# A change to a kernel

A Trainium2 kernel in raw Bass. Each change is traced through the code before it is run; then its result is given, and at the end why.

## The inputs

The reference program's inputs, by name, type and shape:

~~~text
L0_attn_x: float32 [2, 1024, 128]
L0_attn_Wq: float32 [128, 128]
L0_attn_Wk: float32 [128, 128]
L0_attn_Wv: float32 [128, 128]
L0_attn_q_gamma: float32 [8]
L0_attn_q_beta: float32 [8]
L0_attn_k_gamma: float32 [8]
L0_attn_k_beta: float32 [8]
L0_attn_Wo: float32 [128, 128]
L0_attn_bo: float32 [128]
L0_ffn_gate_w: float32 [16, 128]
L0_ffn_gate_b: float32 [16]
L0_ffn_We1: float32 [16, 128, 64]
L0_ffn_be1: float32 [16, 64]
L0_ffn_We2: float32 [16, 64, 128]
L0_ffn_be2: float32 [16, 128]
L0_ffn_We3: float32 [16, 128, 64]
L0_ffn_be3: float32 [16, 64]
L0_ffn_ws1: float32 [128, 128]
L0_ffn_bs1: float32 [128]
L0_ffn_ws2: float32 [128, 128]
L0_ffn_bs2: float32 [128]
L0_ffn_ws3: float32 [128, 128]
L0_ffn_bs3: float32 [128]
~~~

## The kernel

This version passes the check below. Parts that the changes do not touch are left out, as marked.

~~~python
from contextlib import ExitStack
import numpy as np
import concourse.bass as bass
from concourse import mybir
F32 = mybir.dt.float32
BF16 = mybir.dt.bfloat16
I32 = mybir.dt.int32
ALU = mybir.AluOpType
ACT = mybir.ActivationFunctionType
AX = mybir.AxisListType
P = 128
B, S, D = 2, 1024, 128
H, HD = 16, 8
E, INTER, NGRP = 16, 64, 4
CH = 512
NX = B * S // CH
TPC = CH // P
KT = S // P
G = 4
NG = H // G
NA = NX * NG
PAIRS = E // 2
UNITS = PAIRS + 1
# ... lines 24 to 28 left out
KR = 8 * len(TERMS_Q)
KM = KR + 2
VC = 16
MASKED = -1e30
RSQRT_SEED = 0x5F3759DF
TWO_ONES = float(np.array([0x3F803F80], np.uint32).view(np.float32)[0])
ST_RING, P_RING, MAX_RING, MOE_RING = 3, 12, 2, 3
ST_BANK, ACC_BANK, MAX_BANK, WORK_BANK, Y_BANK = 0, 3, 4, 6, 7
def bursts_of(c):
    out = [[([(j, kt, 0, CH, 0)], None) for j in range(G)] for kt in range(4 * c)]
    out.append([([(j, 4 * c, 0, CH, 0)], slice(0, 1)) for j in range(G)])
    out.append([([(j, 4 * c + 1, 0, 384, 128), (j, 4 * c + 3, 384, 128, 384)], slice(0, 4, 3)) for j in range(G)])
    out.append([([(j, 4 * c + 2, 0, 256, 256), (j + 2, 4 * c + 2, 256, 256, 256)], slice(0, 4, 2)) for j in range(2)])
    return out
def max_units_of(c):
    units = [("full", qt, [j], 512) for qt in range(TPC) for j in range(G)] if c else []
    for qt in range(TPC):
        keys = P * (qt + 1)
# ... lines 47 to 176 stand in the diff
    return sum(FILLS_READ[FILLS[n][0]][1] == reader for n in range(upto))
def layer_kernel(nc, x, Wq, Wk, Wv, q_gamma, q_beta, k_gamma, k_beta, Wo, bo, gate_w, gate_b,
                 We1, be1, We2, be2, We3, be3, ws1, bs1, ws2, bs2, ws3, bs3,
                 c_ident, c_center, c_causal, c_rope, c_rank, out):
    x_v = x.rearrange("b (h t p) d -> (b h) p t d", p=P, t=TPC)
    out_v = out.rearrange("b (h t p) d -> (b h) p t d", p=P, t=TPC)
    combine_dram = nc.dram_tensor("combine_scratch", [NX, E, CH], F32, kind="Internal").ap()
    with ExitStack() as ctx:
        def sb(name, shape, dt=F32):
            return ctx.enter_context(nc.sbuf_tensor(name, shape, dt))
# ... lines 187 to 189 left out
        ident = sb("ident", [P, P])
# ... lines 191 to 194 left out
        rope = sb("rope", [P, KT, 2, HD])
# ... lines 196 to 200 left out
        gb = sb("gb", [P, 4, HD])
        gb_rot = sb("gb_rot", [P, 4, HD])
        g_cos = sb("g_cos", [P, 2, KT, HD])
        g_sin = sb("g_sin", [P, 2, KT, HD])
        g_add = sb("g_add", [P, 2, KT, HD])
        g_tmp = sb("g_tmp", [P, 2, KT, HD])
# ... lines 207 to 224 left out
        qk = sb("qk", [P, 2, TPC, H, HD])
# ... lines 226 to 234 left out
        k_st = sb("k_st", [P, B, H // 2, S], BF16)
        v_ones = sb("v_ones", [P, B, KT, H, VC])
# ... lines 237 to 241 left out
        probs = sb("probs", [P, P_RING, CH])
# ... lines 243 to 246 left out
        x2T = sb("x2T", [P, 2, CH])
# ... lines 248 to 259 left out
        ld_x = [sem(f"ld_x{i}") for i in range(NX)]
        ld_attn = sem("ld_attn")
        ld_rope = sem("ld_rope")
# ... lines 263 to 273 left out
        exp_done = sem("exp_done")
        o_ready = sem("o_ready")
        work_read_act = sem("work_read_act")
        part_hi = sem("part_hi")
        part_mid = sem("part_mid")
        gate_exp = sem("gate_exp")
        act_u = sem("act_u")
        act_t = sem("act_t")
        v_set = sem("v_set")
        k_set = sem("k_set")
        masked = sem("masked")
# ... lines 285 to 290 left out
        tables_ready = sem("tables_ready")
        rope_a = sem("rope_a")
        chain = sem("chain")
        max_free = sem("max_free")
        work_read_dve = sem("work_read_dve")
# ... lines 296 to 300 left out
        h_ready = sem("h_ready")
        h_used = sem("h_used")
        out_ready = sem("out_ready")
        N_ATTN, N_ROPE, N_MOE = 7, 6, 15
        def bank(n):
# ... lines 306 to 312 left out
        def _(sp):
            for w, dst in ((Wq, 0), (Wk, 1), (Wv, 2), (Wo, 3)):
                sp.dma_start(w_raw[:, dst, :], w).then_inc(ld_attn, 16)
            sp.dma_start(ident[:, :], c_ident).then_inc(ld_attn, 16)
            sp.dma_start(center[:, :], c_center).then_inc(ld_attn, 16)
            sp.dma_start(gate_raw[:, :], gate_w).then_inc(ld_attn, 16)
            sp.dma_start(rope[:, :, :, :], c_rope).then_inc(ld_rope, 16)
            for n, v in enumerate((q_gamma, q_beta, k_gamma, k_beta)):
                sp.dma_start(gb[:, n, :], v.partition_broadcast(P)).then_inc(ld_rope, 16)
            sp.dma_start(bo_b[:, :], bo.partition_broadcast(P)).then_inc(ld_rope, 16)
            for i in range(1, NX):
                sp.dma_start(xs[:, i, :, :], x_v[i]).then_inc(ld_x[i], 16)
            sp.dma_start(causal[:, :], c_causal).then_inc(ld_moe, 16)
            sp.dma_start(rank[:, :], c_rank).then_inc(ld_moe, 16)
            sp.dma_start(gate_bb[:, :], gate_b.partition_broadcast(P)).then_inc(ld_moe, 16)
            for w, dst, shared in ((We1, w1, ws1), (We3, w3, ws3)):
                sp.dma_start(dst[:, 0:PAIRS, :].rearrange("d p (e i) -> d (p e) i", e=2),
                             w.rearrange("e d i -> d e i")).then_inc(ld_moe, 16)
                sp.dma_start(dst[:, PAIRS, :], shared).then_inc(ld_moe, 16)
            sp.dma_start(w2[:, 0:PAIRS, :], We2.rearrange("(p e) i d -> (e i) p d", e=2)).then_inc(ld_moe, 16)
            sp.dma_start(w2[:, PAIRS, :], ws2).then_inc(ld_moe, 16)
            for v, dst, shared in ((be1, b1, bs1), (be3, b3, bs3)):
                sp.dma_start(dst[:, 0:PAIRS], v.rearrange("(p e) i -> (e i) p", e=2),
                             allow_slow_non_contiguous=True).then_inc(ld_moe, 16)
# ... lines 337 to 348 stand in the diff
                        sp.wait_ge(parts_lo, 2 * x + which + 1)
                    for t in [t for t, p in enumerate(terms) if p == part]:
                        for par in range(2):
                            rows = slice(64 * par + 8 * t, 64 * par + 8 * t + 8)
# ... lines 353 to 395 stand in the diff
                w = fill("weights", 0)
                pe.wait_ge(ld_attn, 16 * N_ATTN)
                pe.matmul(w[:, 0:P], w_raw[:, 0, :], center[:, :], start=True, stop=True)
                pe.matmul(w[:, P:2 * P], w_raw[:, 1, :], center[:, :], start=True, stop=True)
                pe.transpose(w[:, 2 * P:3 * P], w_raw[:, 2, :], ident[:, :]).then_inc(work_full, 1)
            def weights2():
                w = fill("weights2", 0)
                pe.transpose(w[:, 0:P], w_raw[:, 3, :], ident[:, :])
                pe.transpose(w[:, P:P + E], gate_raw[:, :], ident[0:E, 0:E]).then_inc(work_full, 1)
            def turn(kind, arg, src, tiles=TPC):
                w = fill(kind, arg)
                for t in range(tiles):
                    last = pe.transpose(w[:, t * P:(t + 1) * P], src(t), ident[:, :])
                last.then_inc(work_full, 1)
            def qkv(tile):
                x, t = tile // TPC, tile % TPC
                w = fill("qkv", tile)
                if tile == 0:
                    pe.wait_ge(work_read_act, 1)
                pe.wait_ge(work_read_act, frees("act", FILL["xT", x] + 1))
                pe.matmul(w[:, 0:3 * P], xnT[:, t * P:(t + 1) * P], w_qkv[:, :], start=True, stop=True
                          ).then_inc(work_full, 1)
            def maxima(a, u):
                x, g = a // NG, a % NG
                b, c = x // 2, x % 2
                n = MAXES[a, u]
                what, qt, heads, keys = max_units_of(c)[u]
# ... lines 423 to 430 stand in the diff
                    for y in range(2 * b, x + 1):
                        pe.wait_ge(stacked[y], 16 * 24)
                if what == "diag":
                    nh = len(heads)
                    v = w[:, 0:nh * keys].rearrange("p (h k) -> p h k", h=nh)[:, :, keys - P:keys]
                    pe.matmul(v, ident_bf[:, :], causal_bf[:, :].unsqueeze(1).broadcast_to([P, nh, P]),
                              start=True, stop=False, skip_group_check=True)
                k0 = c * CH if what == "diag" else 0
                for i, j in enumerate(heads):
                    par, m = j % 2, 2 * g + j // 2
                    q0 = qt * P
                    last = pe.matmul(w[:, i * keys:(i + 1) * keys], q_st[64 * par:64 * par + KR, x % 2, m, q0:q0 + P],
                                     k_st[64 * par:64 * par + KR, b, m, k0:k0 + keys],
                                     start=(what == "full"), stop=True, skip_group_check=True)
                last.then_inc(max_full, 1)
            def max_turn(a):
# ... lines 447 to 449 left out
                for qt in range(TPC):
                    src = negmax[:, 2 * qt:2 * qt + 2, :, :].rearrange("p a r m -> p (a r m)")
                    last = pe.transpose(wb[0:8, qt * P:(qt + 1) * P], src, ident_bf[:, :])
                last.then_inc(work_full, 1)
            def scores(s, i):
# ... lines 455 to 463 left out
                for j, kt, col, cols, q0 in bursts_of(c)[k][i][0]:
                    par, m = j % 2, 2 * g + j // 2
                    last = pe.matmul(w[:, col:col + cols], k_st[64 * par:64 * par + KM, b, m, kt * P:(kt + 1) * P],
# ... lines 467 to 469 left out
            def pv(s):
# ... lines 471 to 479 left out
                todo = [(r, n) for i, (regions, _) in enumerate(bursts_of(c)[k]) for n in [BANKS[s, i]] for r in regions]
                todo.sort(key=lambda rn: (rn[0][1], rn[0][0]))
                for (j, kt, col, cols, q0), n in todo:
                    last = pe.matmul(acc[32 * j:32 * j + VC, q0:q0 + cols], v_ones[:, b, kt, G * g + j, :],
# ... lines 484 to 507 left out
            def moe(x, n):
                if n == 0 and x == 0:
                    pe.wait_ge(ld_moe, 16 * N_MOE)
                half, u = unit(n)
                w = fill("moe", (x, n))
                rhs = x2T[:, x % 2, half * HALF:(half + 1) * HALF]
                pe.matmul(w[:, 0:HALF], w1[:, u, :], rhs, start=True, stop=True)
                pe.matmul(w[:, HALF:CH], w3[:, u, :], rhs, start=True, stop=True).then_inc(work_full, 1)
# ... lines 516 to 578 left out
        def _(act):
            act.dma_start(xs[:, 0, :, :], x_v[0]).then_inc(ld_x[0], 16)
            def exp(s, i):
                n = BANKS[s, i]
                act.wait_ge(scores_full, n + 1)
                if n >= P_RING:
                    old = next(q for q in range(len(BURSTS)) if BANKS_TO[q] > n - P_RING)
# ... lines 586 to 591 left out
            def qkv(tile):
                x, t = tile // TPC, tile % TPC
                b, kt = x // 2, tile % KT
                act.wait_ge(work_full, turned("qkv", tile))
                w = wbank("qkv", tile)
# ... lines 597 to 605 left out
            def leading_part(kind, x):
                which = int(kind == "kT")
# ... lines 608 to 611 left out
            def moe(x, n):
                at, u = 2 * UNITS * x + n, unit(n)[1]
                act.wait_ge(work_full, turned("moe", (x, n)))
                if x == 0 and n == 0:
                    act.wait_ge(consts, 2)
                if at >= MOE_RING:
                    act.wait_ge(h_used, at - MOE_RING + 1)
                act.activation(mu[:, at % MOE_RING, :], wbank("moe", (x, n))[:, 0:HALF], ACT.Identity,
                               bias=b1h[:, u:u + 1], scale=0.5).then_inc(act_u, 1)
                act.wait_ge(act_u, at + 1)
                act.activation(mt[:, at % MOE_RING, :], mu[:, at % MOE_RING, :], ACT.Tanh).then_inc(act_t, 1)
            def leave(a):
                act.wait_ge(pv_done, max(s for s, (q, _) in enumerate(BURSTS) if q == a) + 1)
                if a >= 1:
                    act.wait_ge(work_full, turned("oT", a - 1))
                act.copy(o_raw[:, :], bank(ACC_BANK)).then_inc(o_ready, 1)
            for kind, arg in SCHEDULE:
                if kind == "weights_read":
                    keep("weights", arg, w_qkv[:, :], 3 * P)
                elif kind == "weights2_read":
                    keep("weights2", arg, w_o[:, :], P + E)
                elif kind == "xT_read":
                    keep("xT", arg, xnT[:, :], CH)
                elif kind == "qkv_read":
# ... lines 636 to 642 stand in the diff
                elif kind == "onT_read":
# ... lines 644 to 650 stand in the diff
                    moe(*arg)
        @block.gpsimd
        def _(pool):
            links = [0]
            def link(ins):
# ... lines 656 to 665 stand in the diff
                    pool.wait_ge(tables_ready, 1)
                pool.wait_ge(rope_a, x + 1)
                for w in range(2):
                    for tab, src, op in ((g_cos, sq, ALU.mult), (g_add, qk, ALU.add)):
                        t = tab[:, w, 4 * c:4 * c + 4, :].unsqueeze(2).broadcast_to([P, TPC, H, HD])
                        last = pool.tensor_tensor(qk[:, w, :, :, :], src[:, w, :, :, :], t, op)
                        if op == ALU.mult:
                            link(last)
                last.then_inc(rope_direct_ready, 1)
            def lower_parts(kind, x):
                which = int(kind == "kT")
                pool.wait_ge(part_mid, 2 * x + which + 1)
# ... lines 678 to 708 stand in the diff
                        pool.wait_ge(ld_combine, 32 * (x + 1))
                    pool.wait_ge(h_ready, at + 1)
                    if at >= MOE_RING:
                        pool.wait_ge(y_done, at - MOE_RING + 1)
                    pool.tensor_tensor(mhc[:, at % MOE_RING, :], mh[:, at % MOE_RING, :],
                                       comb_b[:, u, half * HALF:(half + 1) * HALF], ALU.mult).then_inc(weighted, 1)
        @block.vector
        def _(dve):
            links = [0]
            def link(ins):
                links[0] += 1
                ins.then_inc(chain, 1)
                dve.wait_ge(chain, links[0])
            def rsqrt(out, v, n):
# ... lines 723 to 725 left out
                for step in range(3):
                    link(dve.scalar_tensor_tensor(out=half, in0=y, scalar=-0.5, in1=y, op0=ALU.mult, op1=ALU.mult))
                    link(dve.tensor_tensor(sq_v, half, v, ALU.mult))
                    last = dve.scalar_tensor_tensor(out=(y if step < 2 else out), in0=sq_v, scalar=1.5, in1=y,
                                                    op0=ALU.add, op1=ALU.mult)
                    link(last)
            def norm(kind, x):
                for t in range(TPC):
                    last = dve.bn_stats(stats[:, t, :], xs[:, x, t, :])
                link(last)
                for t in range(TPC):
                    last = dve.bn_aggr(mv[:, t, :], stats[:, t, :])
                link(last)
                link(dve.tensor_scalar(rstd[:, :], mv[:, :, 1], EPS, None, ALU.add))
                rsqrt(rstd[:, :], rstd[:, :], TPC)
                dst, ready = (xn, xn_ready) if kind == "norm" else (xn2, xn2_ready)
                if x >= 1:
                    dve.wait_ge(work_full, turned("xT" if kind == "norm" else "x2T", x - 1))
                for t in range(TPC):
                    last = dve.tensor_scalar(dst[:, t, :], xs[:, x, t, :], mv[:, t, 0:1], rstd[:, t:t + 1],
                                             ALU.subtract, ALU.mult)
                last.then_inc(ready, 1)
# ... lines 748 to 812 left out
                dve.tensor_copy(maxT[:, a % 2, :], wbank("mturn", a).bitcast(BF16)[0:8, 0:CH]).then_inc(work_read_dve, 1)
# ... lines 814 to 842 left out
            def route1(x):
# ... lines 844 to 854 left out
            def route2(x):
# ... lines 856 to 861 left out
            def route3(x):
                two_largest(lg[:, 5, :, :], rank[:, :].unsqueeze(1).broadcast_to([P, TPC, E]), E,
                            [lg[:, 6 + i, :, :] for i in range(4)], (red[:, 5, :], red[:, 6, :]), lg[:, 10, :, :])
                dve.tensor_tensor(lg[:, 11, :, :], lg[:, 2, :, :], lg[:, 10, :, :], ALU.mult).then_inc(comb_ready, 1)
            def combine_rows(x):
                dve.wait_ge(work_full, turned("cT", x))
                if x >= 1:
                    dve.wait_ge(st_combine, 16 * x)
                    dve.wait_ge(y_done, 2 * UNITS * x)
                dve.tensor_copy(combT[0:E, :], wbank("cT", x)[0:E, :]).then_inc(work_read_dve, 1)
            def moe(x, n):
                at, u = 2 * UNITS * x + n, unit(n)[1]
                dve.wait_ge(act_t, at + 1)
                if at >= 1:
                    dve.wait_ge(h_ready, at)
                dve.scalar_tensor_tensor(out=mw[:, :], in0=mt[:, at % MOE_RING, :], scalar=1.0, in1=mu[:, at % MOE_RING, :],
                                         op0=ALU.add, op1=ALU.mult).then_inc(h_used, 1)
                dve.wait_ge(h_used, at + 1)
                if at >= MOE_RING:
                    dve.wait_ge(y_done, at - MOE_RING + 1)
# ... lines 882 to 904 stand in the diff
                    dve.wait_ge(work_read_dve, frees("dve", turned("proj", arg)))
                    norm(kind, arg)
                elif kind == "headsum":
                    head_sums(arg)
                elif kind == "headrstd":
                    head_rstd(arg)
                elif kind == "headscale":
                    head_scale(arg)
                elif kind == "rope":
                    rope_rotated(arg)
                elif kind == "rope_sum":
                    rope_sum(arg)
                elif kind in ("qT_rest", "kT_rest"):
                    remainder(kind[:2], arg)
                    if kind == "kT_rest" and arg == 0:
                        dve.wait_ge(ld_moe, 16 * N_MOE)
                        dve.wait_ge(ld_attn, 16 * N_ATTN)
# ... lines 922 to 928 stand in the diff
                elif kind == "mcopy":
                    max_copy(arg)
                elif kind == "oT_read":
                    normalise(arg)
                elif kind == "proj_read":
                    dve.wait_ge(work_full, turned("proj", arg))
                    dve.wait_ge(xbo_ready, arg + 1)
                    dve.tensor_tensor(xs[:, arg, :, :], wbank("proj", arg).rearrange("p (t d) -> p t d", t=TPC),
                                      xs[:, arg, :, :], ALU.add).then_inc(work_read_dve, 1)
                elif kind == "gate_read":
                    router(arg)
                elif kind == "route1":
# ... lines 941 to 958 left out
def shape_constants():
    f = np.float32
    ident = np.eye(P, dtype=f)
# ... lines 962 to 968 left out
    rope = np.stack([cos, sin], axis=1).reshape(KT, P, 2, HD).transpose(1, 0, 2, 3)
    rank = np.broadcast_to(np.arange(E, 0, -1, dtype=f), (P, E))
    return {"c_ident": ident, "c_center": center, "c_causal": causal, "c_rope": rope, "c_rank": rank}
def kernel(**inputs):
# ... lines 973 to 977 left out
    for name, a in given.items():
        a = np.ascontiguousarray(a)
        arrays["in_" + name] = a
        args.append(nc.dram_tensor("in_" + name, a.shape, mybir.dt.from_np(a.dtype), kind="ExternalInput").ap())
# ... lines 982 to 985 left out
~~~

## The check

Each version is built for the chip and then run in the instruction-level simulator with its race detector on. The run must end, and the outputs must be finite and agree with the reference within bounds. A version can fail by a data race, a semaphore race, a deadlock, NaN or inf, wrong values, a read of memory that it has not written, or a refusal by the build. The simulator fills memory that was never written with NaN and refuses most reads of bytes that still belong to an earlier tile.

## Change 1, to the kernel above

~~~diff
--- before.py
+++ after.py
@@ -47,130 +47,237 @@
         for j in range(2):
             units += [("diag", qt, [j, j + 2], keys)] if qt < 2 else [("diag", qt, [j], keys), ("diag", qt, [j + 2], keys)]
     return units
+def unit(n):
+    return n // UNITS, (n % UNITS + PAIRS) % UNITS
 FILLS_READ = {"weights": ("weights_read", "act"), "weights2": ("weights2_read", "act"), "xT": ("xT_read", "act"),
               "qkv": ("qkv_read", "act"), "qT": ("qT_rest", "dve"), "kT": ("kT_rest", "dve"),
               "mturn": ("mcopy", "dve"), "oT": ("oT_read", "dve"), "onT": ("onT_read", "act"),
               "proj": ("proj_read", "dve"), "x2T": ("x2T_read", "act"), "gate": ("gate_read", "dve"),
               "cT": ("cT_read", "dve"), "moe": ("moe_dve", "experts")}
-READ_STAGES = {stage for stage, _ in FILLS_READ.values()}
-def stages(names, arg):
-    return [(name, arg) for name in names.split()]
-def prep(x):
-    tiles = [TPC * x + t for t in range(TPC)]
-    return (stages("norm xT xT_read", x) + [stage for t in tiles for stage in stages("qkv qkv_read", t)]
-            + stages("headsum headrstd headscale rope rope_sum qT qT_lead qT_rest kT kT_lead kT_rest", x))
-def epilogue(x):
-    return stages("onT onT_read proj proj_read norm2 x2T x2T_read gate gate_read route1 route2 route3 cT cT_read", x)
-def moe(x):
-    out = []
-    for n in range(2 * UNITS + 1):
-        if n < 2 * UNITS:
-            out.append(("moe", (x, n)))
-        if n >= 1:
-            out.append(("moe_y", (x, n - 1)))
-        if n < 2 * UNITS:
-            out += stages("moe_act moe_dve", (x, n))
-    return out + [("final", x)]
+READS = {stage: reader for stage, reader in FILLS_READ.values()}
+LENGTHS = {
+    "pe": {"weights": .8, "weights2": .3, "xT": .44, "qkv": .65, "qT": .44, "kT": .44, "scores": .22, "mturn": .25,
+           "pv": .92, "oT": .44, "onT": .44, "proj": .87, "x2T": .44, "gate": .87, "cT": .44, "moe": .86,
+           "moe_y": .45, "max": .25},
+    "act": {"weights_read": .4, "weights2_read": .2, "xT_read": .5, "qkv_read": .85, "qT_lead": .5, "kT_lead": .5,
+            "exp": .49, "leave": .5, "onT_read": .5, "x2T_read": .5, "gate_exp": .2, "moe_act": .75},
+    "dve": {"norm": 2.6, "tables": 2.0, "headsum": 1.2, "headrstd": 3.2, "headscale": 1.2, "rope": 1.6,
+            "rope_sum": 1.5, "qT_rest": 1.1, "kT_rest": 1.1, "maxred": .6, "mneg": .4, "mcopy": .6, "oT_read": .65,
+            "proj_read": .6, "norm2": 2.6, "gate_read": .4, "route1": 1.2, "route2": 1.8, "route3": 2.0,
+            "cT_read": .6, "moe_dve": .8, "final": .6},
+    "pool": {"ones": 5.2, "xbo": 1.3, "rope_pool": 4.9, "qT_low": 1.2, "kT_low": 1.2, "mask": .35, "weight": .75},
+    "sp": {"stack": .6, "mrow": .2, "cstore": .1, "cload": .2, "store": .1},
+}
+ENGINE = {kind: engine for engine, kinds in LENGTHS.items() for kind in kinds}
+DMA_DONE = {"stack": 9.5, "mrow": 3.2, "cstore": 2.3, "cload": 6.0, "store": 3.0}
+SIGNAL = 0.12
 def plan():
     bursts = [(a, k) for a in range(NA) for k in range(len(bursts_of(a // NG % 2)))]
     first = {a: min(s for s, (q, _) in enumerate(bursts) if q == a) for a in range(NA)}
-    last_burst = len(bursts)
-    first[NA] = last_burst
-    order, banks, unread = [], {}, {}
-    def emit(stage, rotate=False):
-        kind, arg = stage
+    first[NA] = len(bursts)
+    banks = [(s, i) for s, (a, k) in enumerate(bursts) for i in range(len(bursts_of(a // NG % 2)[k]))]
+    units = [(a, u) for a in range(NA) for u in range(len(max_units_of(a // NG % 2)))]
+    burst_end = {s: max(n for n, (q, _) in enumerate(banks) if q == s) for s in range(len(bursts))}
+    needs, urgency = {}, {}
+    def add(kind, arg, key, *after):
+        assert (kind, arg) not in needs
+        needs[kind, arg] = [q for q in after if q is not None]
+        urgency[kind, arg] = key
+    def old(kind, arg, ok):
+        return (kind, arg) if ok else None
+    add("weights", 0, -30)
+    add("weights_read", 0, -30, ("weights", 0))
+    add("weights2", 0, -29)
+    add("weights2_read", 0, -29, ("weights2", 0))
+    add("tables", 0, -20, ("norm", 0))
+    add("ones", 0, -40)
+    add("ones", 1, -12, ("kT_low", 0))
+    def window(lo, hi, what):
+        return {stage: lo + n * (hi - lo) / len(what) for n, stage in enumerate(what)}
+    for x in range(NX):
+        lo, hi = PREP_WINDOWS[x](first)
+        tiles = range(TPC * x, TPC * x + TPC)
+        names = (["norm", "xbo", "xT", "xT_read"] + [n for t in tiles for n in (("qkv", t), ("qkv_read", t))] +
+                 ["headsum", "headrstd", "headscale", "rope_pool", "rope", "rope_sum", "qT", "qT_lead", "qT_rest",
+                  "qT_low", "kT", "kT_lead", "kT_rest", "kT_low"])
+        at = window(lo, hi, names)
+        p = x - 1
+        add("norm", x, at["norm"], old("xT", p, x))
+        add("xbo", x, at["xbo"] + 3, ("norm", x))
+        add("xT", x, at["xT"], ("norm", x), ("weights", 0))
+        add("xT_read", x, at["xT_read"], ("xT", x), old("qkv", TPC * x - 1, x))
+        for t in tiles:
+            add("qkv", t, at["qkv", t], ("xT_read", x), ("weights_read", 0), old("qkv", t - 1, t))
+            add("qkv_read", t, at["qkv_read", t], ("qkv", t), ("ones", x // 2), old("rope_sum", p, x))
+        add("headsum", x, at["headsum"], *[("qkv_read", t) for t in tiles])
+        add("headrstd", x, at["headrstd"], ("headsum", x))
+        add("headscale", x, at["headscale"], ("headrstd", x))
+        add("rope_pool", x, at["rope_pool"], ("headscale", x), ("tables", 0))
+        add("rope", x, at["rope"], ("headscale", x), ("tables", 0))
+        add("rope_sum", x, at["rope_sum"], ("rope", x), ("rope_pool", x), old("kT", p, x))
+        for w, k in enumerate("qk"):
+            add(k + "T", x, at[k + "T"], ("rope_sum", x), old("qT", x, w))
+            add(k + "T_lead", x, at[k + "T_lead"], (k + "T", x), old("stack", (p, 1, 1), x), old("qT_lead", x, w))
+            add(k + "T_rest", x, at[k + "T_rest"], (k + "T_lead", x))
+            add(k + "T_low", x, at[k + "T_low"], (k + "T_rest", x), old("qT_low", x, w))
+            add("stack", (x, w, 0), at[k + "T_lead"], (k + "T_lead", x),
+                ("scores", banks[burst_end[first[NG * (x - 1)] - 1]]) if x >= 2 and w == 0 else None,
+                old("ones", x // 2, w),
+                old("stack", (x, 0, 1), w))
+            add("stack", (x, w, 1), at[k + "T_low"], (k + "T_low", x), ("stack", (x, w, 0)))
+    for n, (a, u) in enumerate(units):
+        x = a // NG
+        lo, hi = (first[a - AHEAD], first[a - AHEAD + 1]) if a >= AHEAD else (-8 + 4 * a, -5 + 4 * a)
+        count = len(max_units_of(x % 2))
+        key = lo + u * (hi - lo) / count
+        add("max", (a, u), key, *[("stack", (y, w, 1)) for y in range(x - x % 2, x + 1) for w in range(2)],
+            old("maxred", units[n - MAX_RING] if n >= MAX_RING else 0, n >= MAX_RING),
+            old("max", units[n - 1], n))
+        add("maxred", (a, u), key, ("max", (a, u)), old("maxred", units[n - 1], n), old("mneg", a - 1, u == 0 and a))
+        if u == count - 1:
+            add("mneg", a, hi, ("maxred", (a, u)), old("mturn", a - 1, a))
+            add("mturn", a, hi, ("mneg", a))
+            add("mcopy", a, hi, ("mturn", a), old("mrow", a - 2, a >= 2))
+            add("mrow", a, hi, ("mcopy", a))
+    for n, (s, i) in enumerate(banks):
+        a, k = bursts[s]
+        prev = banks[n - 1] if n else None
+        reuse = next((q for q in range(len(bursts)) if burst_end[q] >= n - P_RING), None) if n >= P_RING else None
+        add("scores", (s, i), s + i / 4, old("scores", prev, n), old("exp", banks[n - ST_RING] if n >= ST_RING else 0, n >= ST_RING),
+            old("mrow", a, k == 0 and i == 0))
+        add("exp", (s, i), s + i / 4, ("scores", (s, i)), old("exp", prev, n), old("pv", reuse, reuse is not None))
+        if bursts_of(a // NG % 2)[k][i][1] is not None:
+            add("mask", (s, i), s + i / 4, ("exp", (s, i)))
+        if n == burst_end[s]:
+            add("pv", s, s + 0.6, old("pv", s - 1, s), ("exp", (s, i)),
+                *[("mask", (s, j)) for j in range(i + 1) if bursts_of(a // NG % 2)[k][j][1] is not None],
+                old("leave", a - 1, k == 0 and a))
+            if s + 1 == first[a + 1]:
+                add("leave", a, s + 1, ("pv", s), old("oT", a - 1, a))
+                add("oT", a, s + 1, ("leave", a))
+                add("oT_read", a, s + 1, ("oT", a), old("onT", a // NG - 1, a >= NG and a % NG == 0), old("oT_read", a - 1, a))
+    for x in range(NX):
+        lo, hi = EPILOGUE_WINDOWS[x](first)
+        names = ("onT onT_read proj proj_read norm2 x2T x2T_read gate gate_read gate_exp route1 route2 route3 "
+                 "cT cT_read cstore cload").split()
+        at = window(lo, hi, names)
+        chain = {"onT": [("oT_read", NG * x + NG - 1)], "proj": [("weights2_read", 0)], "proj_read": [("xbo", x)],
+                 "norm2": [old("x2T", x - 1, x)], "x2T_read": [old("moe", (x - 2, 2 * UNITS - 1), x >= 2)],
+                 "cT_read": [old("cstore", x - 1, x), old("moe_y", (x - 1, 2 * UNITS - 1), x)],
+                 "cload": [old("weight", (x - 1, 2 * UNITS - 1), x)]}
+        for n, name in enumerate(names):
+            add(name, x, at[name], old(names[n - 1], x, n), *chain.get(name, []))
+        lo, hi = MOE_WINDOWS[x](first)
+        for n in range(2 * UNITS):
+            key = lo + n * (hi - lo) / (2 * UNITS)
+            g = 2 * UNITS * x + n
+            def back(kind, d):
+                return old(kind, divmod(g - d, 2 * UNITS), g >= d)
+            add("moe", (x, n), key, ("x2T_read", x), back("moe", 1))
+            add("moe_act", (x, n), key, ("moe", (x, n)), back("moe_dve", MOE_RING), back("moe_act", 1))
+            add("moe_dve", (x, n), key, ("moe_act", (x, n)), back("moe_y", MOE_RING), back("moe_dve", 1))
+            shared = unit(n)[1] == PAIRS
+            if not shared:
+                add("weight", (x, n), key, ("moe_dve", (x, n)), ("cload", x), back("moe_y", MOE_RING))
+            add("moe_y", (x, n), key, ("moe_dve" if shared else "weight", (x, n)), back("moe_y", 1),
+                old("final", x - 1, n == 0 and x), old("cT_read", x, n == 2 * UNITS - 1))
+        add("final", x, hi, ("moe_y", (x, 2 * UNITS - 1)), old("store", x - 1, x))
+        add("store", x, hi, ("final", x))
+    def length(kind, arg):
+        if kind in ("max", "maxred"):
+            what, _, heads, keys = max_units_of(arg[0] // NG % 2)[arg[1]]
+            cols = len(heads) * keys
+            return cols / 2400 + .07 * (what == "diag") if kind == "max" else cols / 960 + .08
+        if kind == "pv":
+            return .92 if bursts[arg][1] < len(bursts_of(bursts[arg][0] // NG % 2)) - 1 else .5
+        return LENGTHS[ENGINE[kind]][kind]
+    users = {stage: [] for stage in needs}
+    missing, ready_at = {}, {}
+    for stage, after in needs.items():
+        missing[stage] = len(after)
+        for q in after:
+            users[q].append(stage)
+    ready = {engine: [] for engine in LENGTHS}
+    for stage, m in missing.items():
+        ready_at[stage] = {"weights": 8.0, "norm": 5.0}.get(stage[0], 0.0)
+        if not m:
+            ready[ENGINE[stage[0]]].append(stage)
+    free_at = {engine: 0.0 for engine in LENGTHS}
+    order, fills, bank_free = [], {}, {bank: 0.0 for bank in (WORK_BANK, MAX_BANK, MAX_BANK + 1)}
+    unread, pending = {}, {"act": [], "dve": [], "experts": []}
+    maxes = 0
+    def bank_for(kind, now):
         if kind in FILLS_READ:
-            to = (WORK_BANK, MAX_BANK, MAX_BANK + 1)[len(banks) % 3] if rotate else WORK_BANK
-            if to in unread:
-                return False
-            banks[stage] = to
-            unread[to] = (FILLS_READ[kind][0], arg)
-        for to in [to for to, reader in unread.items() if reader == stage]:
-            del unread[to]
-        order.append(stage)
-        return True
-    def emit_all(todo):
-        todo = [list(q) for q in todo]
-        while any(todo):
-            done = [q for q in todo if q and emit(q[0], rotate=True)]
-            assert done
-            for q in done:
-                q.pop(0)
-    x0 = prep(0)
-    q = [stage for stage in x0 if stage[0] in ("qkv", "qkv_read")]
-    at = x0.index(q[0])
-    q = [q[0], q[2], q[1], q[4], q[3], q[6], q[5], q[7]]
-    emit_all([stages("weights weights_read weights2 weights2_read", 0)])
-    emit_all([x0[:at] + q + x0[at + len(q):]])
-    emit_all([prep(1)[:-6]])
-    assert not unread
-    early = len(banks)
-    for a in (0, 1):
-        for stage in [("max", (a, u)) for u in range(len(max_units_of(0)))] + stages("mneg mturn mcopy", a):
-            assert emit(stage)
-    base, start = [], {}
-    for s, (a, k) in enumerate(bursts):
-        start[s] = len(base)
-        ahead = []
-        if a + 2 < NA:
-            n, m = len(max_units_of((a + 2) // NG % 2)), first[a + 1] - first[a]
-            ahead = [("max", (a + 2, u)) for u in range(n * k // m, n * (k + 1) // m)]
-        nb = len(bursts_of(a // NG % 2)[k])
-        for i in range(nb):
-            base.append(("scores", (s, i)))
-            base += ahead[i * len(ahead) // nb:(i + 1) * len(ahead) // nb]
-            if i == 1 and s >= 2:
-                base.append(("pv", s - 2))
-    start[last_burst] = len(base)
-    streams = []
-    def stream(what, lo, hi):
-        lo, hi = start[lo], start[hi]
-        streams.append([(lo + n * (hi - lo) // len(what), stage) for n, stage in enumerate(what)])
-    for a in range(NA - 1):
-        p = base.index(("pv", first[a + 1] - 1)) + 1
-        streams.append([(p, ("leave", a)), (p + 2, ("oT", a)), (p + 4, ("oT_read", a))])
-    for a in range(2, NA):
-        p = base.index(("max", (a, len(max_units_of(a // NG % 2)) - 1))) + 1
-        streams.append([(p, ("mneg", a)), (p + 1, ("mturn", a)), (p + 3, ("mcopy", a))])
-    for what, lo, hi in WINDOWS(first):
-        stream(what, lo, hi)
-    for p, item in enumerate(base):
-        for q in streams:
-            if q and q[0][0] <= p and emit(q[0][1]):
-                q.pop(0)
-        assert emit(item)
-    left = [[stage for _, stage in q] for q in streams if q]
-    for q in left:
-        for stage in q:
-            assert emit(stage)
-    late = len(banks)
-    for stage in [("pv", last_burst - 2), ("pv", last_burst - 1)] + stages("leave oT oT_read", NA - 1):
-        assert emit(stage, rotate=True)
-    e, m = epilogue(NX - 1), moe(NX - 1)
-    at = e.index(("gate_read", NX - 1)) + 1
-    for stage in e[:at]:
-        assert emit(stage, rotate=True)
-    emit_all([e[at:], m])
-    return bursts, order, banks, early, late
-def WINDOWS(first):
-    return [(prep(1)[-6:], 0, first[1]),
-            (prep(2), first[2], first[5]), (prep(3), first[6], first[9]),
-            (epilogue(0), first[4] + 4, first[6]), (moe(0), first[6], first[8] + 2),
-            (epilogue(1), first[8] + 3, first[11]), (moe(1), first[11], first[13] + 4),
-            (epilogue(2), first[12] + 4, first[14]), (moe(2), first[14], first[16])]
-BURSTS, SCHEDULE, FILL_BANKS, EARLY, LATE = plan()
-BANKS = {key: n for n, key in enumerate(arg for kind, arg in SCHEDULE if kind == "scores")}
+            allowed = [WORK_BANK] + ([MAX_BANK, MAX_BANK + 1] if maxes in (0, len(units)) and (
+                not maxes or ("maxred", units[-1]) in done) else [])
+            return next((q for q in allowed if q not in unread and bank_free[q] <= now), None)
+        if kind == "max" and maxes < MAX_RING and MAX_BANK + maxes in unread:
+            return None
+        return 0
+    done, now = {}, 0.0
+    while len(order) < len(needs):
+        progress = False
+        for engine in LENGTHS:
+            if free_at[engine] > now:
+                continue
+            able = []
+            for stage in ready[engine]:
+                kind, arg = stage
+                if ready_at[stage] > now:
+                    continue
+                if kind in READS and pending[READS[kind]][0] != stage:
+                    continue
+                if engine == "pe" and bank_for(kind, now) is None:
+                    continue
+                able.append((urgency[stage], stage[0], str(stage[1]), stage))
+            if not able:
+                continue
+            stage = min(able)[3]
+            kind, arg = stage
+            ready[engine].remove(stage)
+            end = now + length(kind, arg) + .03
+            free_at[engine] = end
+            order.append(stage)
+            progress = True
+            if kind == "max":
+                maxes += 1
+            if kind in FILLS_READ:
+                fills[stage] = bank_for(kind, now)
+                unread[fills[stage]] = (FILLS_READ[kind][0], arg)
+                pending[FILLS_READ[kind][1]].append((FILLS_READ[kind][0], arg))
+            if kind in READS:
+                pending[READS[kind]].pop(0)
+                for q in [q for q, reader in unread.items() if reader == stage]:
+                    del unread[q]
+                    bank_free[q] = end + SIGNAL
+            done[stage] = end
+            for q in users[stage]:
+                missing[q] -= 1
+                same = ENGINE[q[0]] == engine and kind not in DMA_DONE
+                ready_at[q] = max(ready_at[q], (now + DMA_DONE[kind] if kind in DMA_DONE else end + SIGNAL * (not same)))
+                if not missing[q]:
+                    ready[ENGINE[q[0]]].append(q)
+        if not progress:
+            later = [t for t in list(free_at.values()) + list(bank_free.values()) +
+                     [ready_at[q] for lst in ready.values() for q in lst] if t > now]
+            now = min(later)
+    return bursts, banks, units, order, fills, max(done.values())
+AHEAD = 2
+PREP_WINDOWS = [lambda f: (-25, -12), lambda f: (-12, f[1]), lambda f: (f[2], f[5]), lambda f: (f[6], f[9])]
+EPILOGUE_WINDOWS = [lambda f: (f[4] + 1, f[5]), lambda f: (f[8] + 1, f[10]), lambda f: (f[12] + 1, f[13]),
+                    lambda f: (f[16], f[16] + 4)]
+MOE_WINDOWS = [lambda f: (f[5], f[8]), lambda f: (f[10], f[13]), lambda f: (f[13], f[16]),
+               lambda f: (f[16] + 3, f[16] + 12)]
+BURSTS, BANK_LIST, UNIT_LIST, SCHEDULE, FILL_BANKS, PLANNED = plan()
+BANKS = {key: n for n, key in enumerate(BANK_LIST)}
 BANKS_TO = {s: max(n for (q, _), n in BANKS.items() if q == s) + 1 for s in range(len(BURSTS))}
-MASKS_TO = {}
-for _s in range(len(BURSTS)):
-    MASKS_TO[_s] = sum(bank[1] is not None for q in range(_s + 1)
-                       for bank in bursts_of(BURSTS[q][0] // NG % 2)[BURSTS[q][1]])
-MAXES = {arg: n for n, arg in enumerate(arg for kind, arg in SCHEDULE if kind == "max")}
+MASKED_BANKS = [q for q in BANK_LIST if bursts_of(BURSTS[q[0]][0] // NG % 2)[BURSTS[q[0]][1]][q[1]][1] is not None]
+MASKS_TO = {s: sum(q <= s for q, _ in MASKED_BANKS) for s in range(len(BURSTS))}
+MAXES = {key: n for n, key in enumerate(UNIT_LIST)}
 FILLS = list(FILL_BANKS)
 FILL = {key: n for n, key in enumerate(FILLS)}
 FILL_BANK = list(FILL_BANKS.values())
-def unit(n):
-    return n // UNITS, (n % UNITS + PAIRS) % UNITS
+POS = {stage: n for n, stage in enumerate(SCHEDULE)}
 def banks_before(a):
     return sum(BURSTS[s][0] < a for s, _ in BANKS)
 def frees(reader, upto):
@@ -337,12 +444,14 @@
                 sp.dma_start(dst[:, PAIRS:UNITS], shared.rearrange("(i o) -> i o", o=1)).then_inc(ld_moe, 16)
             sp.dma_start(b2[0:E, :], be2).then_inc(ld_moe, 16)
             sp.dma_start(b2[E:E + 1, :], bs2.rearrange("(o d) -> o d", o=1)).then_inc(ld_moe, 16)
-            def stack(x, which):
+            def stack(x, which, lower):
                 b, c = x // 2, x % 2
                 terms = (TERMS_Q, TERMS_K)[which]
-                if which == 0 and x >= 2:
+                if which == 0 and x >= 2 and not lower:
                     sp.wait_ge(scores_full, banks_before(NG * (x - 1)))
-                for part in range(3):
+                if which == 1 and not lower:
+                    sp.wait_ge(k_set, x // 2 + 1)
+                for part in (1, 2) if lower else (0,):
                     if part == 0:
                         sp.wait_ge(part_hi, 2 * x + which + 1)
                     elif part == 1:
@@ -353,43 +462,44 @@
                             sp.dma_start(k_st[rows, b, :, c * CH:(c + 1) * CH] if which else q_st[rows, x % 2, :, :],
                                          parts[64 * par:64 * par + 64, which, part, :]).then_inc(stacked[x], 16)
             for kind, arg in SCHEDULE:
-                if kind == "qT_rest":
-                    stack(arg, 0)
-                elif kind == "kT_rest":
-                    sp.wait_ge(k_set, arg // 2 + 1)
-                    stack(arg, 1)
-                elif kind == "mcopy":
+                if kind == "stack":
+                    stack(*arg)
+                elif kind == "mrow":
                     x, g = arg // NG, arg % NG
                     b, c = x // 2, x % 2
                     sp.wait_ge(work_read_dve, frees("dve", FILL["mturn", arg] + 1))
                     for par in range(2):
                         sp.dma_start(q_st[64 * par + KR:64 * par + KM, x % 2, 2 * g:2 * g + 2, :],
                                      maxT[4 * par:4 * par + 4, arg % 2, :]).then_inc(maxrow_in[arg % 2], 16)
-                elif kind == "cT_read":
+                elif kind == "cstore":
                     x = arg
                     sp.wait_ge(work_read_dve, frees("dve", FILL["cT", x] + 1))
                     sp.dma_start(combine_dram[x], combT[0:E, :]).then_inc(st_combine, 16)
+                elif kind == "cload":
+                    x = arg
                     sp.wait_ge(st_combine, 16 * (x + 1))
                     if x >= 1:
                         sp.wait_ge(weighted, 2 * PAIRS * x)
                     for e in range(2):
                         src = combine_dram[x].rearrange("(m e) q -> e m q", e=2)[e]
                         sp.dma_start(comb_b[64 * e:64 * e + 64, :, :], src.partition_broadcast(64)).then_inc(ld_combine, 16)
-                elif kind == "final":
+                elif kind == "store":
                     sp.wait_ge(out_ready, arg + 1)
                     sp.dma_start(out_v[arg], fin[:, :, :]).then_inc(stored, 16)
             sp.wait_ge(stored, 16 * NX)
         @block.tensor
         def _(pe):
+            def wait_read(engine, n):
+                reader = FILLS_READ[FILLS[n][0]][1]
+                read = {"act": work_read_act, "dve": work_read_dve, "experts": h_ready}[reader]
+                engine.wait_ge(read, frees(reader, n + 1))
             def fill(kind, arg):
                 n = FILL[kind, arg]
                 before = [m for m in range(n) if FILL_BANK[m] == FILL_BANK[n]]
                 if before:
                     last = before[-1]
-                    reader = FILLS_READ[FILLS[last][0]][1]
-                    read = {"act": work_read_act, "dve": work_read_dve, "experts": h_ready}[reader]
-                    pe.wait_ge(read, frees(reader, last + 1))
-                if n >= LATE and FILL_BANK[n] != WORK_BANK:
+                    wait_read(pe, last)
+                if FILL_BANK[n] != WORK_BANK and POS[kind, arg] > POS["max", UNIT_LIST[-1]]:
                     pe.wait_ge(max_free, len(MAXES))
                 return bank(FILL_BANK[n])
             def weights():
@@ -423,8 +533,10 @@
                 w = bank(MAX_BANK + n % MAX_RING)
                 if n == 0:
                     pe.wait_ge(consts, 1)
-                    pe.wait_ge(work_read_act, frees("act", EARLY))
-                    pe.wait_ge(work_read_dve, frees("dve", EARLY))
+                if n < MAX_RING:
+                    here = [m for m in range(len(FILLS)) if FILL_BANK[m] == MAX_BANK + n and POS[FILLS[m]] < POS["max", (a, u)]]
+                    if here:
+                        wait_read(pe, here[-1])
                 if n >= MAX_RING:
                     pe.wait_ge(max_free, n - MAX_RING + 1)
                 if u == 0:
@@ -636,7 +748,7 @@
                     qkv(arg)
                 elif kind in ("qT_lead", "kT_lead"):
                     leading_part(kind[:2], arg)
-                elif kind == "scores":
+                elif kind == "exp":
                     exp(*arg)
                 elif kind == "leave":
                     leave(arg)
@@ -644,7 +756,7 @@
                     keep("onT", arg, o_normT[:, :], CH)
                 elif kind == "x2T_read":
                     keep("x2T", arg, x2T[:, arg % 2, :], CH)
-                elif kind == "gate_read":
+                elif kind == "gate_exp":
                     act.wait_ge(work_read_dve, frees("dve", turned("gate", arg)))
                     act.activation(lg[:, 1, :, :], lg[:, 0, :, :], ACT.Exp).then_inc(gate_exp, 1)
                 elif kind == "moe_act":
@@ -656,10 +768,6 @@
                 links[0] += 1
                 ins.then_inc(pool_chain, 1)
                 pool.wait_ge(pool_chain, links[0])
-            def set_ones(b):
-                pool.memset(k_st[:, b, :, :].rearrange("p m q -> p (m q)").bitcast(F32), TWO_ONES).then_inc(k_set, 1)
-                pool.memset(v_ones[:, b, :, :, :], 1.0).then_inc(v_set, 1)
-            set_ones(0)
             def rope_direct(x):
                 c = x % 2
                 if x == 0:
@@ -678,31 +786,30 @@
                 pool.tensor_tensor(parts[:, which, 2, :], resid[:, which, :], parts[:, which, 1, :],
                                    ALU.subtract).then_inc(parts_lo, 1)
             for kind, arg in SCHEDULE:
-                if kind == "norm":
+                if kind == "ones":
+                    pool.memset(k_st[:, arg, :, :].rearrange("p m q -> p (m q)").bitcast(F32), TWO_ONES).then_inc(k_set, 1)
+                    pool.memset(v_ones[:, arg, :, :, :], 1.0).then_inc(v_set, 1)
+                elif kind == "xbo":
                     if arg == 0:
                         pool.wait_ge(ld_rope, 16 * N_ROPE)
                     pool.wait_ge(xn_ready, arg + 1)
                     pool.tensor_tensor(xs[:, arg, :, :], xs[:, arg, :, :],
                                        bo_b[:, :].unsqueeze(1).broadcast_to([P, TPC, P]), ALU.add
                                        ).then_inc(xbo_ready, 1)
-                elif kind == "rope":
+                elif kind == "rope_pool":
                     rope_direct(arg)
-                elif kind in ("qT_rest", "kT_rest"):
+                elif kind in ("qT_low", "kT_low"):
                     lower_parts(kind[:2], arg)
-                    if kind == "kT_rest" and arg == 0:
-                        set_ones(1)
-                elif kind == "scores":
+                elif kind == "mask":
                     s, i = arg
                     a, k = BURSTS[s]
-                    blocks = bursts_of(a // NG % 2)[k][i][1]
-                    if blocks is not None:
-                        n = BANKS[arg]
-                        pool.wait_ge(exp_done, n + 1)
-                        v = probs[:, n % P_RING, :].rearrange("p (r q) -> p r q", q=P)[:, blocks, :]
-                        pool.affine_select(out=v, in_=v, compare_op=ALU.is_ge, fill=0.0, base=0,
-                                           pattern=[[0, v.shape[1]], [1, P]], channel_multiplier=-1
-                                           ).then_inc(masked, 1)
-                elif kind == "moe_dve" and unit(arg[1])[1] < PAIRS:
+                    blocks, n = bursts_of(a // NG % 2)[k][i][1], BANKS[arg]
+                    pool.wait_ge(exp_done, n + 1)
+                    v = probs[:, n % P_RING, :].rearrange("p (r q) -> p r q", q=P)[:, blocks, :]
+                    pool.affine_select(out=v, in_=v, compare_op=ALU.is_ge, fill=0.0, base=0,
+                                       pattern=[[0, v.shape[1]], [1, P]], channel_multiplier=-1
+                                       ).then_inc(masked, 1)
+                elif kind == "weight":
                     x, n = arg
                     at, (half, u) = 2 * UNITS * x + n, unit(n)
                     if n == 1:
@@ -882,23 +989,24 @@
                 dve.scalar_tensor_tensor(out=mh[:, at % MOE_RING, :], in0=wbank("moe", (x, n))[:, HALF:CH],
                                          scalar=b3[:, u:u + 1], in1=mw[:, :], op0=ALU.add, op1=ALU.mult
                                          ).then_inc(h_ready, 1)
+            def tables():
+                dve.wait_ge(ld_rope, 16 * N_ROPE)
+                dve.tensor_copy(gb_rot[:, :, 0:4], gb[:, :, 1::2])
+                link(dve.tensor_copy(gb_rot[:, :, 4:8], gb[:, :, 0::2]))
+                for w in range(2):
+                    def affine(m, i, w=w):
+                        return m[:, 2 * w + i, :].unsqueeze(1).broadcast_to([P, KT, HD])
+                    dve.tensor_tensor(g_cos[:, w, :, :], rope[:, :, 0, :], affine(gb, 0), ALU.mult)
+                    dve.tensor_tensor(g_sin[:, w, :, :], rope[:, :, 1, :], affine(gb_rot, 0), ALU.mult)
+                    dve.tensor_tensor(g_add[:, w, :, :], rope[:, :, 0, :], affine(gb, 1), ALU.mult)
+                    link(dve.tensor_tensor(g_tmp[:, w, :, :], rope[:, :, 1, :], affine(gb_rot, 1), ALU.mult))
+                dve.tensor_tensor(g_add[:, :, :, :], g_add[:, :, :, :], g_tmp[:, :, :, :], ALU.add).then_inc(tables_ready, 1)
             link(dve.memset(combT[:, :], 1.0))
             dve.memset(bank(ACC_BANK), 0.0)
-            dve.wait_ge(ld_x[0], 16)
-            norm("norm", 0)
-            dve.wait_ge(ld_rope, 16 * N_ROPE)
-            dve.tensor_copy(gb_rot[:, :, 0:4], gb[:, :, 1::2])
-            link(dve.tensor_copy(gb_rot[:, :, 4:8], gb[:, :, 0::2]))
-            for w in range(2):
-                def affine(m, i, w=w):
-                    return m[:, 2 * w + i, :].unsqueeze(1).broadcast_to([P, KT, HD])
-                dve.tensor_tensor(g_cos[:, w, :, :], rope[:, :, 0, :], affine(gb, 0), ALU.mult)
-                dve.tensor_tensor(g_sin[:, w, :, :], rope[:, :, 1, :], affine(gb_rot, 0), ALU.mult)
-                dve.tensor_tensor(g_add[:, w, :, :], rope[:, :, 0, :], affine(gb, 1), ALU.mult)
-                link(dve.tensor_tensor(g_tmp[:, w, :, :], rope[:, :, 1, :], affine(gb_rot, 1), ALU.mult))
-            dve.tensor_tensor(g_add[:, :, :, :], g_add[:, :, :, :], g_tmp[:, :, :, :], ALU.add).then_inc(tables_ready, 1)
             for kind, arg in SCHEDULE:
-                if kind == "norm" and arg >= 1:
+                if kind == "tables":
+                    tables()
+                elif kind == "norm":
                     dve.wait_ge(ld_x[arg], 16)
                     norm(kind, arg)
                 elif kind == "norm2":
@@ -922,7 +1030,7 @@
                         dve.tensor_copy(ident_bf[:, :], ident[:, :])
                         dve.tensor_copy(causal_bf[:, :], causal[:, :]).then_inc(consts, 1)
                         dve.tensor_scalar(b1h[:, :], b1[:, :], 0.5, None, ALU.mult).then_inc(consts, 1)
-                elif kind == "max":
+                elif kind == "maxred":
                     maxima(*arg)
                 elif kind == "mneg":
                     max_negate(arg)
~~~

### Trace

1. The hunks in diff order.
   - Planner: `plan()` becomes a list scheduler over `needs`, `urgency` and `ready_at`. It yields `SCHEDULE`, `FILL_BANKS` (banks 6, 4, 5), `BANK_LIST` and `UNIT_LIST`. `unit` moves; `MASKS_TO` and `MAXES` are rebuilt, `POS` is new; `EARLY` and `LATE` go.
   - SP: `stack` splits into upper and lower parts (`k_set`, `part_hi`, `parts_lo`, `stacked`). `mrow`, `cstore`, `cload` and `store` become stages.
   - PE: `wait_read`; the `fill` condition uses `POS`; the first two maxima wait on the last early fill of their bank.
   - ACT: `exp` and `gate_exp` stage names.
   - Pool: `ones`, `xbo`, `rope_pool`, `qT_low`/`kT_low`, `mask` and `weight` stages.
   - DVE: `tables()` and `norm` 0 enter the schedule; `maxred` stage.

2. Stack split. `for part in (1, 2) if lower else (0,)` gives part 0, then parts 1 and 2. Is the K wait lost for the lower half? `if which == 1 and not lower: sp.wait_ge(k_set, x // 2 + 1)` precedes it on the same queue, because `("stack", (x, w, 1))` needs `("stack", (x, w, 0))`. The readers wait for 16 * 24 on `stacked[y]`. Six terms over two `par` values make 12 DMAs per kind and 24 per chunk, so only the full count matters. For x = 2, `scores_full >= banks_before(4)` covers all scores of x = 0 before `q_st[.., 0]` is overwritten. This closes.

3. `mrow`. For a = 8 (x = 2, g = 0) it writes `q_st[64*par+KR.., 0, 0:2]`. Could scores of x = 0 still read there? Maxima of a = 8 need both stacks of x = 2, and SP has then already passed its `scores_full` wait in its own order. `mcopy` a needs `mrow` a-2, which protects `maxT[:, a % 2]`. This closes as far as the printed lines go.

4. Counter order. `work_full` counts in fill order, and `FILLS` follows dispatch order, which is also PE order. Readers are popped through `pending[...]`, so ACT and DVE read in fill order and `frees(reader, upto)` stays consistent. `MAXES` follows `UNIT_LIST`, and each `max` needs its predecessor. `moe` n = 0 and n = 9 give `unit` = (0, 8) and (1, 8), both shared, so `weight` first runs at n = 1, where `if n == 1` holds the `ld_combine` wait. This closes.

5. Banks 4 and 5. A fill may use them only with `maxes` 0, or at the end after the last `maxred`. The first max in bank `MAX_BANK + n` waits through `wait_read(pe, here[-1])`. The last use is guarded by `pe.wait_ge(max_free, len(MAXES))` when `POS[kind, arg] > POS["max", UNIT_LIST[-1]]`. This closes.

6. Pool. `ones` 0 has urgency -40 and is ready at 0, so it leads the queue. `ones` 1 follows `kT_low` 0, and `stack (2, 1, 0)` waits `k_set >= 2`. `xbo` keeps its `xn_ready` and `ld_rope` waits. `mask` is limited to banks with blocks and waits on `exp_done`. The place where `rope_a` is incremented is left out. `tables` stands after `norm` 0 and before `rope` in DVE order, and Pool waits on `tables_ready` at x = 0.

7. Start of the PE order. The old plan emitted `stages("weights weights_read weights2 weights2_read", 0)`, so `weights` always led. The new one has `add("weights", 0, -30)` and `add("weights2", 0, -29)`, both without a predecessor. Is the order still forced? Initial readiness is `ready_at[stage] = {"weights": 8.0, "norm": 5.0}.get(stage[0], 0.0)`. So `weights` is ready at 8.0, while `weights2` is absent from the dict and gets 0.0.

8. First planner trip, now = 0.0, engine `pe`: `free_at` is 0. The ready list holds `weights` and `weights2`. `weights` is skipped by `if ready_at[stage] > now: continue`. `weights2` is not in `READS`, and `bank_for("weights2", 0.0)` returns bank 6, since `unread` is empty and `bank_free[6]` is 0. It is the only able stage, so its better-ranked sibling at -30 does not count. PE order therefore begins with `("weights2", 0)`, and `weights` is issued at 8.0 or later.

9. What `weights2` waits for. Its body is `w = fill("weights2", 0)`, then `pe.transpose(w[:, 0:P], w_raw[:, 3, :], ident[:, :])` and `pe.transpose(w[:, P:P + E], gate_raw[:, :], ident[0:E, 0:E])`. In `fill`, n = 0, so `before` is empty and no wait is emitted. `POS` is far below the last max, and the bank is 6, so the `max_free` wait is not emitted either. The only printed wait on these loads at that point, `pe.wait_ge(ld_attn, 16 * N_ATTN)`, sits in `weights()`, now later in the PE stream.

10. The writers. SP issues `sp.dma_start(w_raw[:, dst, :], w).then_inc(ld_attn, 16)` for dst = 0..3, then `ident`, `center` and `gate_raw`; 7 * 16 = 112 is the full count. The Trainium skill's DMA page puts a fixed cost of about 2 µs on each transfer and says data has landed only once the full increment has arrived; the architecture page says engines run in parallel and are ordered only by semaphores. So the reads of `w_raw[:, 3, :]`, `ident` and `gate_raw` are unordered with the DMA writes of the same SBUF bytes. A wait in left-out code ahead of the PE loop would alter this; none is printed.

11. Does something later repair it? ACT's `weights2_read` waits for `work_full` and copies the bank into `w_o`; it cannot restore order to reads already made. `pe.wait_ge(work_read_act, 1)` in `qkv` is now met by the `weights2` read, but the next wait, `frees("act", FILL["xT", x] + 1)`, covers `weights` too, so that part is harmless. The unloaded bytes would also be NaN, and `w_o` would carry them into the projection, a second symptom of the same fault.

12. Weighing. The stack split, counters, banks and Pool stages hold where printed. The certain fault is `weights2` leading the PE stream without the `ld_attn` wait. It occurs on every run because the plan is deterministic. It is met at the first PE instructions and is at root an unordered PE read against a DMA write, so a data race is forecast, with NaN as the competing first report.

Verdict before the run: it fails with a data race (chance of passing: 6 in 100).

### Result

The version read memory that it had not written, or went out of bounds.

~~~text
RuntimeError: Attempt to read data for sbuf tensor ident (id: 6) accessed memory that's uninitialized
~~~

## Trying a fix

Steps 7 to 10 already found this fault: `ident` in the message is the operand of the first transpose in `weights2()`. That call now leads the PE stream without the `ld_attn` wait. A wait for all 7 loads inside `weights2()` makes the read safe in whichever order `plan()` picks.

~~~diff
--- before.py
+++ after.py
@@ -511,4 +511,5 @@
             def weights2():
                 w = fill("weights2", 0)
+                pe.wait_ge(ld_attn, 16 * N_ATTN)
                 pe.transpose(w[:, 0:P], w_raw[:, 3, :], ident[:, :])
                 pe.transpose(w[:, P:P + E], gate_raw[:, :], ident[0:E, 0:E]).then_inc(work_full, 1)
~~~

The count of 112 is reached only when all seven loads have landed, so `w_raw`, `ident` and `gate_raw` are written and ordered before the first transpose. SP issues these loads before its loop and without a wait, so no deadlock arises. The plan, counters and banks stay as they were. The remaining risk is a second fault in the new order of stages, above all in left-out waits, that the early stop hid; the printed waits match the planner's needs. Chance of passing: 77 in 100.

The patched version passed the check.

The run confirms that a full `ld_attn` wait in `weights2()` is enough for the check; the patched version was not run on a chip. It cures the fault and leaves `plan()` untouched. The tensor engine still takes `weights2` first, but now holds there for all seven loads, after which the same wait in `weights()` is already met. The ready-time dict is another place to mend: 8.0 for `weights2` too would let urgency put `weights` first.

## Why change 1 failed

The deciding rule comes from the check: a read such as that of `ident` here must not reach memory that has not been written. The Trainium skill's DMA page adds that only the full increment means all data has landed, so a chip could read stale operands into `w_o` (not run).

Before the change, `stages("weights weights_read weights2 weights2_read", 0)` put `weights` first, and its wait also covered `weights2` on the same engine.

The trace in hindsight. Step 12 went wrong, in choosing the symptom; steps 7 to 10 found the cause. It held that the fault is "at root an unordered PE read against a DMA write, so a data race is forecast, with NaN as the competing first report". That assumed without checking that the race report comes before the check on unwritten bytes. Step 11 likewise let the transpose read NaN and carry it on into `w_o`.

The printed order pointed to the other symptom. `weights2` leads the tensor engine's queue with no wait, while `ident` is the fifth of SP's transfers (after four into `w_raw`). So the read comes before the first write of those bytes, and the check lists a read of memory not written as its own failure. The run stopped at that read, before any NaN could travel.

The counts in steps 4 and 10 hold on recount. The six terms of step 2 rest on `TERMS_Q`, which is left out; they agree with the printed wait for 16 * 24.

To carry over. When a fixed stage order becomes a planned one, check that each stage relying on a wait inside another stage on the same engine is still ordered after that wait, directly or through other stages, or carries a sufficient wait itself; urgency does not order stages whose ready times differ. If the first reader then runs before anything has written those bytes, the likely report is one of an unwritten read, as in this run, rather than of a data race.
